# Start offsets for the state-update and output-free semaphores, and the first-trip waits of the raw two-thread kernel

A Trainium2 kernel in raw Bass, reviewed for correctness before it was run.

## The reference

~~~python
import numpy as np
import jax
import jax.numpy as jnp
def _softmax(x, axis=-1):
    return jax.nn.softmax(x, axis=axis)
def _gelu(x):
    return jax.nn.gelu(x, approximate=True)
def _silu(x):
    return jax.nn.silu(x)
def _sigmoid(x):
    return jax.nn.sigmoid(x)
def _layernorm(x, axis=-1, eps=1e-05):
    m = jnp.mean(x, axis=axis, keepdims=True)
    v = jnp.var(x, axis=axis, keepdims=True)
    return (x - m) / jnp.sqrt(v + eps)
def _scatter_add(tgt, idx, src, axis=0):
    return tgt.at[idx].add(src)
def _segment_sum(src, seg, n):
    return jax.ops.segment_sum(src, seg, n)
kernel_name = 'mk_macaron_d2_jaxref_r8_224ec2'
def setup_inputs(seed: int=0):
    np.random.seed(seed)
    _w = jnp.asarray
    def _L0_attn_setup():
        import jax, jax.numpy as jnp
        import numpy as np
        D_MODEL = 128
        STATE_DIM = 16
        BATCH = 32
        SEQ = 256
        def _selective_scan(delta, A, B, C):
            def step(state, inp):
                delta_t, B_t, C_t = inp
                state = jnp.exp(A * delta_t) * state + B_t
                y = jnp.sum(state * C_t, axis=-1)
                return (state, y)
            b = delta.shape[0]
            init = jnp.zeros((b, A.shape[0]), dtype=delta.dtype)
            xs = (jnp.swapaxes(delta, 0, 1), jnp.swapaxes(B, 0, 1), jnp.swapaxes(C, 0, 1))
            _, ys = jax.lax.scan(step, init, xs)
            return jnp.swapaxes(ys, 0, 1)
        key = jax.random.key(seed)
        k_x, k_win, k_bin, k_wout, k_bout = jax.random.split(key, 5)
        proj_dim = 2 * D_MODEL + 3 * STATE_DIM
        x = jax.random.normal(k_x, (BATCH, SEQ, D_MODEL), dtype=jnp.float32)
        W_in = jax.random.normal(k_win, (D_MODEL, proj_dim), dtype=jnp.float32) * 0.02
        b_in = jnp.zeros((proj_dim,), dtype=jnp.float32)
        W_out = jax.random.normal(k_wout, (D_MODEL, D_MODEL), dtype=jnp.float32) * 0.02
        b_out = jnp.zeros((D_MODEL,), dtype=jnp.float32)
        A_log = -jnp.log(jnp.arange(1, STATE_DIM + 1, dtype=jnp.float32))
        return {'x': x, 'W_in': W_in, 'b_in': b_in, 'A_log': A_log, 'W_out': W_out, 'b_out': b_out}
    _L0_attn_in = _L0_attn_setup()
    def _L0_ffn_setup():
        import jax, jax.numpy as jnp
        import numpy as np
        LN_EPS = 1e-05
        def layer_norm(x, g, b):
            mu = jnp.mean(x, axis=-1, keepdims=True)
            var = jnp.mean(jnp.square(x - mu), axis=-1, keepdims=True)
            return (x - mu) * jax.lax.rsqrt(var + LN_EPS) * g + b
        def ternary_quant(w):
            scale = 1.0 / jnp.clip(jnp.mean(jnp.abs(w)), 1e-05)
            wq = jnp.clip(jnp.round(w * scale), -1.0, 1.0) / scale
            return w + jax.lax.stop_gradient(wq - w)
        key = jax.random.key(seed)
        ks = jax.random.split(key, 3)
        dim, hidden = (128, 512)
        B, S = (8, 128)
        x = jax.random.normal(ks[0], (B, S, dim), dtype=jnp.float32)
        w1 = jax.random.normal(ks[1], (hidden, dim), dtype=jnp.float32) * 0.02
        w2 = jax.random.normal(ks[2], (dim, hidden), dtype=jnp.float32) * 0.02
        return {'x': x, 'ln1_g': jnp.ones((dim,), jnp.float32), 'ln1_b': jnp.zeros((dim,), jnp.float32), 'w1': w1, 'b1': jnp.zeros((hidden,), jnp.float32), 'ln2_g': jnp.ones((hidden,), jnp.float32), 'ln2_b': jnp.zeros((hidden,), jnp.float32), 'w2': w2, 'b2': jnp.zeros((dim,), jnp.float32)}
    _L0_ffn_in = _L0_ffn_setup()
    def _L1_attn_setup():
        import jax, jax.numpy as jnp
        import numpy as np
        CHUNK = 32
        key = jax.random.key(seed)
        ks = jax.random.split(key, 8)
        d_model, d_inner, n_state, dt_rank, k = (128, 256, 16, 64, 3)
        B, L = (2, 128)
        s = 0.02
        return {'x': jax.random.normal(ks[0], (B, L, d_model), jnp.float32), 'W_in': jax.random.normal(ks[1], (2 * d_inner, d_model), jnp.float32) * s, 'b_in': jnp.zeros((2 * d_inner,), jnp.float32), 'conv_w': jax.random.normal(ks[2], (d_inner, 1, k), jnp.float32) * s, 'conv_b': jnp.zeros((d_inner,), jnp.float32), 'W_x': jax.random.normal(ks[3], (dt_rank + 2 * n_state, d_inner), jnp.float32) * s, 'W_dt': jax.random.normal(ks[4], (d_inner, dt_rank), jnp.float32) * s, 'b_dt': jnp.zeros((d_inner,), jnp.float32), 'A_log': jax.random.normal(ks[5], (d_inner, n_state), jnp.float32), 'W_out': jax.random.normal(ks[6], (d_model, d_inner), jnp.float32) * s, 'b_out': jnp.zeros((d_model,), jnp.float32)}
    _L1_attn_in = _L1_attn_setup()
    def _L1_ffn_setup():
        import jax, jax.numpy as jnp
        import numpy as np
        B, S, D, H, M, E, K = (8, 256, 128, 256, 64, 8, 2)
        EH = H // 2
        def _layernorm(x, g, b, eps=1e-05):
            mu = jnp.mean(x, axis=-1, keepdims=True)
            var = jnp.var(x, axis=-1, keepdims=True)
            return (x - mu) * jax.lax.rsqrt(var + eps) * g + b
        key = jax.random.key(seed)
        ks = jax.random.split(key, 16)
        sc = lambda *shape: 1.0 / np.sqrt(shape[0])
        return {'inputs_embeds': jax.random.normal(ks[0], (B, S, D), jnp.float32), 'W_enc': jax.random.normal(ks[1], (D, H), jnp.float32) * sc(D), 'b_enc': jnp.zeros((H,), jnp.float32), 'W_s2c': jax.random.normal(ks[2], (H, M), jnp.float32) * sc(H), 'b_s2c': jnp.zeros((M,), jnp.float32), 'Wr': jax.random.normal(ks[3], (M, E), jnp.float32) * sc(M), 'br': jnp.zeros((E,), jnp.float32), 'W1': jax.random.normal(ks[4], (E, M, EH), jnp.float32) * sc(M), 'b1': jnp.zeros((E, EH), jnp.float32), 'W2': jax.random.normal(ks[5], (E, EH, M), jnp.float32) * sc(EH), 'b2': jnp.zeros((E, M), jnp.float32), 'W_c2s': jax.random.normal(ks[6], (M, H), jnp.float32) * sc(M), 'b_c2s': jnp.zeros((H,), jnp.float32), 'W_dec': jax.random.normal(ks[7], (H, D), jnp.float32) * sc(H), 'b_dec': jnp.zeros((D,), jnp.float32), 'ln_g': jnp.ones((D,), jnp.float32), 'ln_b': jnp.zeros((D,), jnp.float32)}
    _L1_ffn_in = _L1_ffn_setup()
    _d = {'L0_attn_x': _L0_attn_in['x'], 'L0_attn_W_in': _L0_attn_in['W_in'], 'L0_attn_b_in': _L0_attn_in['b_in'], 'L0_attn_A_log': _L0_attn_in['A_log'], 'L0_attn_W_out': _L0_attn_in['W_out'], 'L0_attn_b_out': _L0_attn_in['b_out'], 'L0_ffn_ln1_g': _L0_ffn_in['ln1_g'], 'L0_ffn_ln1_b': _L0_ffn_in['ln1_b'], 'L0_ffn_w1': _L0_ffn_in['w1'], 'L0_ffn_b1': _L0_ffn_in['b1'], 'L0_ffn_ln2_g': _L0_ffn_in['ln2_g'], 'L0_ffn_ln2_b': _L0_ffn_in['ln2_b'], 'L0_ffn_w2': _L0_ffn_in['w2'], 'L0_ffn_b2': _L0_ffn_in['b2'], 'L1_attn_W_in': _L1_attn_in['W_in'], 'L1_attn_b_in': _L1_attn_in['b_in'], 'L1_attn_conv_w': _L1_attn_in['conv_w'], 'L1_attn_conv_b': _L1_attn_in['conv_b'], 'L1_attn_W_x': _L1_attn_in['W_x'], 'L1_attn_W_dt': _L1_attn_in['W_dt'], 'L1_attn_b_dt': _L1_attn_in['b_dt'], 'L1_attn_A_log': _L1_attn_in['A_log'], 'L1_attn_W_out': _L1_attn_in['W_out'], 'L1_attn_b_out': _L1_attn_in['b_out'], 'L1_ffn_W_enc': _L1_ffn_in['W_enc'], 'L1_ffn_b_enc': _L1_ffn_in['b_enc'], 'L1_ffn_W_s2c': _L1_ffn_in['W_s2c'], 'L1_ffn_b_s2c': _L1_ffn_in['b_s2c'], 'L1_ffn_Wr': _L1_ffn_in['Wr'], 'L1_ffn_br': _L1_ffn_in['br'], 'L1_ffn_W1': _L1_ffn_in['W1'], 'L1_ffn_b1': _L1_ffn_in['b1'], 'L1_ffn_W2': _L1_ffn_in['W2'], 'L1_ffn_b2': _L1_ffn_in['b2'], 'L1_ffn_W_c2s': _L1_ffn_in['W_c2s'], 'L1_ffn_b_c2s': _L1_ffn_in['b_c2s'], 'L1_ffn_W_dec': _L1_ffn_in['W_dec'], 'L1_ffn_b_dec': _L1_ffn_in['b_dec'], 'L1_ffn_ln_g': _L1_ffn_in['ln_g'], 'L1_ffn_ln_b': _L1_ffn_in['ln_b']}
    _x0 = _d['L0_attn_x']
    _d['L0_attn_x'] = jax.random.normal(jax.random.fold_in(jax.random.key(seed), 1), (8, 512, 128), dtype=_x0.dtype)
    del _x0
    return _d
def reference(L0_attn_x, L0_attn_W_in, L0_attn_b_in, L0_attn_A_log, L0_attn_W_out, L0_attn_b_out, L0_ffn_ln1_g, L0_ffn_ln1_b, L0_ffn_w1, L0_ffn_b1, L0_ffn_ln2_g, L0_ffn_ln2_b, L0_ffn_w2, L0_ffn_b2, L1_attn_W_in, L1_attn_b_in, L1_attn_conv_w, L1_attn_conv_b, L1_attn_W_x, L1_attn_W_dt, L1_attn_b_dt, L1_attn_A_log, L1_attn_W_out, L1_attn_b_out, L1_ffn_W_enc, L1_ffn_b_enc, L1_ffn_W_s2c, L1_ffn_b_s2c, L1_ffn_Wr, L1_ffn_br, L1_ffn_W1, L1_ffn_b1, L1_ffn_W2, L1_ffn_b2, L1_ffn_W_c2s, L1_ffn_b_c2s, L1_ffn_W_dec, L1_ffn_b_dec, L1_ffn_ln_g, L1_ffn_ln_b):
    def _L0_attn_ref(x, W_in, b_in, A_log, W_out, b_out):
        import jax, jax.numpy as jnp
        import numpy as np
        D_MODEL = 128
        STATE_DIM = 16
        BATCH = 32
        SEQ = 256
        def _selective_scan(delta, A, B, C):
            def step(state, inp):
                delta_t, B_t, C_t = inp
                state = jnp.exp(A * delta_t) * state + B_t
                y = jnp.sum(state * C_t, axis=-1)
                return (state, y)
            b = delta.shape[0]
            init = jnp.zeros((b, A.shape[0]), dtype=delta.dtype)
            xs = (jnp.swapaxes(delta, 0, 1), jnp.swapaxes(B, 0, 1), jnp.swapaxes(C, 0, 1))
            _, ys = jax.lax.scan(step, init, xs)
            return jnp.swapaxes(ys, 0, 1)
        xz = jnp.einsum('bsd,dp->bsp', x, W_in) + b_in
        d, n = (D_MODEL, STATE_DIM)
        xm = xz[..., :d]
        z = xz[..., d:2 * d]
        Bm = xz[..., 2 * d:2 * d + n]
        Cm = xz[..., 2 * d + n:2 * d + 2 * n]
        delta = jax.nn.softplus(xz[..., 2 * d + 2 * n:])
        A = -jnp.exp(A_log)
        y = _selective_scan(delta, A, Bm, Cm)
        y = y[..., None] * jax.nn.gelu(z, approximate=False)
        return jnp.einsum('bsd,de->bse', y, W_out) + b_out
    def _L0_ffn_ref(x, ln1_g, ln1_b, w1, b1, ln2_g, ln2_b, w2, b2):
        import jax, jax.numpy as jnp
        import numpy as np
        LN_EPS = 1e-05
        def layer_norm(x, g, b):
            mu = jnp.mean(x, axis=-1, keepdims=True)
            var = jnp.mean(jnp.square(x - mu), axis=-1, keepdims=True)
            return (x - mu) * jax.lax.rsqrt(var + LN_EPS) * g + b
        def ternary_quant(w):
            scale = 1.0 / jnp.clip(jnp.mean(jnp.abs(w)), 1e-05)
            wq = jnp.clip(jnp.round(w * scale), -1.0, 1.0) / scale
            return w + jax.lax.stop_gradient(wq - w)
        h = layer_norm(x, ln1_g, ln1_b)
        h = jnp.einsum('bsd,hd->bsh', h, ternary_quant(w1)) + b1
        h = jax.nn.gelu(h, approximate=False)
        h = layer_norm(h, ln2_g, ln2_b)
        out = jnp.einsum('bsh,dh->bsd', h, ternary_quant(w2)) + b2
        return out
    def _L1_attn_ref(x, W_in, b_in, conv_w, conv_b, W_x, W_dt, b_dt, A_log, W_out, b_out):
        import jax, jax.numpy as jnp
        import numpy as np
        CHUNK = 32
        Bsz, L, _ = x.shape
        d_inner, n_state = A_log.shape
        dt_rank = W_dt.shape[1]
        k = conv_w.shape[-1]
        xr = x @ W_in.T + b_in
        xc, res = jnp.split(xr, 2, axis=-1)
        h = jnp.transpose(xc, (0, 2, 1))
        h = jax.lax.conv_general_dilated(h, conv_w, window_strides=(1,), padding=[(k - 1, 0)], dimension_numbers=('NCH', 'OIH', 'NCH'), feature_group_count=d_inner)
        h = h + conv_b[None, :, None]
        u = jax.nn.silu(jnp.transpose(h, (0, 2, 1)))
        xp = u @ W_x.T
        dlt, Bm, Cm = jnp.split(xp, [dt_rank, dt_rank + n_state], axis=-1)
        delta = jax.nn.softplus(dlt @ W_dt.T + b_dt)
        A = -jnp.exp(A_log)
        dA = jnp.exp(jnp.einsum('bld,dn->bldn', delta, A))
        dBu = jnp.einsum('bld,bln,bld->bldn', delta, Bm, u)
        nc = L // CHUNK
        dA_c = dA.reshape(Bsz, nc, CHUNK, d_inner, n_state).transpose(2, 0, 1, 3, 4)
        dBu_c = dBu.reshape(Bsz, nc, CHUNK, d_inner, n_state).transpose(2, 0, 1, 3, 4)
        C_c = Cm.reshape(Bsz, nc, CHUNK, n_state).transpose(2, 0, 1, 3)
        def step(carry, inp):
            a, bu, c = inp
            carry = a * carry + bu
            y = jnp.einsum('bkdn,bkn->bkd', carry, c)
            return (carry, y)
        init = jnp.zeros((Bsz, nc, d_inner, n_state), x.dtype)
        _, ys = jax.lax.scan(step, init, (dA_c, dBu_c, C_c))
        y = ys.transpose(1, 2, 0, 3).reshape(Bsz, L, d_inner)
        y = y * jax.nn.silu(res)
        return y @ W_out.T + b_out
    def _L1_ffn_ref(inputs_embeds, W_enc, b_enc, W_s2c, b_s2c, Wr, br, W1, b1, W2, b2, W_c2s, b_c2s, W_dec, b_dec, ln_g, ln_b):
        import jax, jax.numpy as jnp
        import numpy as np
        B, S, D, H, M, E, K = (8, 256, 128, 256, 64, 8, 2)
        EH = H // 2
        def _layernorm(x, g, b, eps=1e-05):
            mu = jnp.mean(x, axis=-1, keepdims=True)
            var = jnp.var(x, axis=-1, keepdims=True)
            return (x - mu) * jax.lax.rsqrt(var + eps) * g + b
        b, s, d = inputs_embeds.shape
        spikes_enc = jax.nn.sigmoid(inputs_embeds @ W_enc + b_enc)
        flat = spikes_enc.reshape(b * s, -1)
        cont = flat @ W_s2c + b_s2c
        probs = jax.nn.softmax(cont @ Wr + br, axis=-1)
        topk_w, topk_idx = jax.lax.top_k(probs, K)
        topk_w = topk_w / jnp.sum(topk_w, axis=-1, keepdims=True)
        gate = jnp.sum(jax.nn.one_hot(topk_idx, E, dtype=cont.dtype) * topk_w[..., None], axis=1)
        h = jax.nn.relu(jnp.einsum('tm,emh->eth', cont, W1) + b1[:, None, :])
        y = jnp.einsum('eth,ehm->etm', h, W2) + b2[:, None, :]
        expert_out = jnp.einsum('etm,te->tm', y, gate)
        spikes_moe = jax.nn.sigmoid(expert_out @ W_c2s + b_c2s)
        spikes_moe = spikes_moe.reshape(b, s, -1)
        decoded = spikes_moe @ W_dec + b_dec
        return _layernorm(decoded, ln_g, ln_b)
    x = L0_attn_x
    x = x + 0.5 * _L0_ffn_ref(_layernorm(x, axis=-1), L0_ffn_ln1_g, L0_ffn_ln1_b, L0_ffn_w1, L0_ffn_b1, L0_ffn_ln2_g, L0_ffn_ln2_b, L0_ffn_w2, L0_ffn_b2)
    x = x + _L0_attn_ref(_layernorm(x, axis=-1), L0_attn_W_in, L0_attn_b_in, L0_attn_A_log, L0_attn_W_out, L0_attn_b_out)
    x = x + 0.5 * _L0_ffn_ref(_layernorm(x, axis=-1), L0_ffn_ln1_g, L0_ffn_ln1_b, L0_ffn_w1, L0_ffn_b1, L0_ffn_ln2_g, L0_ffn_ln2_b, L0_ffn_w2, L0_ffn_b2)
    x = x + 0.5 * _L1_ffn_ref(_layernorm(x, axis=-1), L1_ffn_W_enc, L1_ffn_b_enc, L1_ffn_W_s2c, L1_ffn_b_s2c, L1_ffn_Wr, L1_ffn_br, L1_ffn_W1, L1_ffn_b1, L1_ffn_W2, L1_ffn_b2, L1_ffn_W_c2s, L1_ffn_b_c2s, L1_ffn_W_dec, L1_ffn_b_dec, L1_ffn_ln_g, L1_ffn_ln_b)
    x = x + _L1_attn_ref(_layernorm(x, axis=-1), L1_attn_W_in, L1_attn_b_in, L1_attn_conv_w, L1_attn_conv_b, L1_attn_W_x, L1_attn_W_dt, L1_attn_b_dt, L1_attn_A_log, L1_attn_W_out, L1_attn_b_out)
    x = x + 0.5 * _L1_ffn_ref(_layernorm(x, axis=-1), L1_ffn_W_enc, L1_ffn_b_enc, L1_ffn_W_s2c, L1_ffn_b_s2c, L1_ffn_Wr, L1_ffn_br, L1_ffn_W1, L1_ffn_b1, L1_ffn_W2, L1_ffn_b2, L1_ffn_W_c2s, L1_ffn_b_c2s, L1_ffn_W_dec, L1_ffn_b_dec, L1_ffn_ln_g, L1_ffn_ln_b)
    return x
_drawn_inputs = setup_inputs
def setup_inputs(seed=0):
    import zlib
    import numpy as np
    out = dict(_drawn_inputs(seed))
    spreads = {'L0_attn_b_in': (0.0, 0.1),
     'L0_attn_b_out': (0.0, 0.1),
     'L0_ffn_ln1_g': (1.0, 0.2),
     'L0_ffn_ln1_b': (0.0, 0.407),
     'L0_ffn_b1': (0.0, 0.1),
     'L0_ffn_ln2_g': (1.0, 0.2),
     'L0_ffn_ln2_b': (0.0, 0.361),
     'L0_ffn_b2': (0.0, 0.1),
     'L1_attn_b_in': (0.0, 0.8),
     'L1_attn_conv_b': (0.0, 0.8),
     'L1_attn_b_dt': (0.0, 0.8),
     'L1_attn_b_out': (0.0, 0.8),
     'L1_ffn_b_enc': (0.0, 1.722),
     'L1_ffn_b_s2c': (0.0, 0.395),
     'L1_ffn_br': (0.0, 0.292),
     'L1_ffn_b1': (0.0, 0.456),
     'L1_ffn_b2': (0.0, 0.335),
     'L1_ffn_b_c2s': (0.0, 0.1),
     'L1_ffn_b_dec': (0.0, 0.1),
     'L1_ffn_ln_g': (1.0, 0.2),
     'L1_ffn_ln_b': (0.0, 0.1)}
    factors = {'L0_attn_A_log': 3.371,
     'L1_attn_W_in': 8.0,
     'L1_attn_conv_w': 8.0,
     'L1_attn_W_x': 8.0,
     'L1_attn_W_dt': 8.0,
     'L1_attn_A_log': 8.0,
     'L1_attn_W_out': 8.0}
    for name, (base, spread) in spreads.items():
        noise = np.random.default_rng([zlib.crc32(name.encode()), seed]).standard_normal(out[name].shape)
        drawn = base * np.exp(spread * noise) if base else spread * noise
        out[name] = jnp.asarray(drawn.astype(out[name].dtype))
    for name, factor in factors.items():
        out[name] = (out[name] * factor).astype(out[name].dtype)
    return out
~~~

## The kernel before

This version passed the check below.

Parts that the change does not touch are left out, as marked.

~~~python
import numpy as np
import concourse.bass as bass
from concourse import mybir
from contextlib import ExitStack
BATCH, SEQ, D = 8, 512, 128
P = 128
TILES = SEQ // P
HIDDEN = 512
HC = HIDDEN // P
STATES = 16
ENC = 256
EC = ENC // P
MOE = 64
EXPERTS = 8
EH = 128
INNER = 256
IC = INNER // P
RANK = 64
CHUNK = 32
TAPS = 3
EPS = 1e-5
F32 = mybir.dt.float32
BF16 = mybir.dt.bfloat16
ALU = mybir.AluOpType
ACT = mybir.ActivationFunctionType
AX = mybir.AxisListType.X
class Signal:
    def __init__(self, sem, per):
        self.sem, self.per = sem, per
    def at(self, i, n):
        return i * self.per + n
class Chain:
    def __init__(self, eng, sem, per, i):
        self.eng, self.sem, self.per, self.i, self.n = eng, sem, per, i, 0
    def add(self, ins):
        ins.then_inc(self.sem, 1)
        self.n += 1
    def wait(self):
        self.eng.wait_ge(self.sem, self.i * self.per + self.n)
def build(nc, A, out):
    ctx = ExitStack()
    with ctx:
        def sb(name, shape, dt=F32):
            return ctx.enter_context(nc.sbuf_tensor(name, shape, dt))
        def pb(name, shape, dt=F32):
            return ctx.enter_context(nc.psum_tensor(name, shape, dt))
        def sem(name):
            return ctx.enter_context(nc.semaphore(name))
        ident = sb("ident", [P, P])
        ones = sb("ones", [P, P])
        mean512 = sb("mean512", [P, P])
        neg_half = sb("neg_half", [P, TILES])
        earlier = sb("earlier", [P, EXPERTS, EXPERTS])
        sel = sb("sel", [96, 2 * STATES, P], BF16)
        columns = sb("vectors", [P, N_COLUMNS])
        ln2g, ln2b, b1, b_enc, b_c2s, mb_in, m_cb, mb_dt = (
            columns[:, at:at + n] for at, n in zip(COLUMNS_AT, COLUMNS.values()))
        w1 = sb("w1", [P, HIDDEN])
        w2 = sb("w2", [P, HC, P + 2])
        qs = sb("qs", [P, 8])
        ln1g = sb("ln1g", [P, 1])
        ln1b = sb("ln1b", [P, 1])
        bias2 = sb("bias2", [P, D])
        aw_z = sb("aw_z", [P, D])
        aw_s = sb("aw_s", [P, 96])
        ab_z = sb("ab_z", [P, 1])
        ab_s = sb("ab_s", [96, 1])
        aA = sb("aA", [96, 1])
        aw_o = sb("aw_o", [P, D])
        ab_o = sb("ab_o", [P, D])
        w_enc = sb("w_enc", [P, ENC])
        w_s2c = sb("w_s2c", [P, EC, MOE])
        b_s2c = sb("b_s2c", [MOE, 1])
        w_r = sb("w_r", [MOE + 1, EXPERTS])
        w_e1 = sb("w_e1", [MOE + 1, EXPERTS, EH])
        w_e2 = sb("w_e2", [P, EXPERTS, MOE])
        b_e2 = sb("b_e2", [MOE, EXPERTS])
        w_c2s = sb("w_c2s", [MOE + EXPERTS, ENC])
        w_dec = sb("w_dec", [P, EC, D])
        b_dec = sb("b_dec", [P, D])
        mlng = sb("mlng", [P, D])
        mlnb = sb("mlnb", [P, D])
        mw_in = sb("mw_in", [P, 2 * INNER])
        m_cw = sb("m_cw", [P, IC, TAPS])
        mw_x = sb("mw_x", [P, IC, RANK + 2 * STATES])
        mw_dt = sb("mw_dt", [RANK, INNER])
        mA = sb("mA", [P, IC, STATES])
        mw_o = sb("mw_o", [P, IC, D])
        mb_o = sb("mb_o", [P, D])
        loads = sem("loads")
        iota_done = sem("iota_done")
        pool_const = sem("pool_const")
        dve_setup = sem("dve_setup")
        act_setup = sem("act_setup")
        pe_setup = sem("pe_setup")
        class Thread:
            def __init__(self, n, lns, moes, ffns, updates, wide):
                self.n = n
                self.he = wide
                self.x = sb(n + "x", [P, TILES, D])
                self.xp = sb(n + "xp", [P, TILES, D])
                self.st = sb(n + "st", [P, TILES, 6])
                self.mv = sb(n + "mv", [P, TILES, 2])
                self.vv = sb(n + "vv", [P, TILES])
                self.rs = sb(n + "rs", [P, TILES])
                self.z = sb(n + "z", [P, TILES, D])
                self.zT = sb(n + "zT", [P, SEQ])
                self.ps = [pb(f"{n}ps{k}", [P, 512]) for k in range(2)]
                self.po = [pb(f"{n}po{k}", [P, 512]) for k in range(2)]
                norms = lns + moes + ffns
                self.var = Signal(sem(n + "var"), norms)
                self.rstd = Signal(sem(n + "rstd"), norms)
                self.xpre = Signal(sem(n + "xpre"), lns)
                self.x_new = Signal(sem(n + "x_new"), updates)
                self.zn = Signal(sem(n + "zn"), lns * TILES)
                self.zt_ps = Signal(sem(n + "zt_ps"), lns)
                self.zt = Signal(sem(n + "zt"), lns)
                self.s1 = sb(n + "s1", [P, EC, SEQ])
                self.cont = sb(n + "cont", [MOE + 1, SEQ])
                self.lg = sb(n + "lg", [P, TILES, EXPERTS])
                self.mx = sb(n + "mx", [P, TILES])
                self.ex = sb(n + "ex", [P, TILES, EXPERTS])
                self.cmp = sb(n + "cmp", [P, TILES, EXPERTS, EXPERTS])
                self.eq = sb(n + "eq", [P, TILES, EXPERTS, EXPERTS])
                self.rk = sb(n + "rk", [P, TILES, EXPERTS])
                self.sm = sb(n + "sm", [P, TILES])
                self.eo = sb(n + "eo", [P, TILES, MOE + EXPERTS])
                self.gy = sb(n + "gy", [P, EXPERTS, MOE])
                self.eoT = sb(n + "eoT", [MOE + EXPERTS, SEQ])
                self.dd = sb(n + "dd", [P, TILES, D])
                self.enc_ps = Signal(sem(n + "enc_ps"), moes * EC)
                self.s1r = Signal(sem(n + "s1r"), moes * EC)
                self.cont_ps = Signal(sem(n + "cont_ps"), moes)
                self.contr = Signal(sem(n + "contr"), moes)
                self.route_ps = Signal(sem(n + "route_ps"), moes)
                self.lgr = Signal(sem(n + "lgr"), moes)
                self.exr = Signal(sem(n + "exr"), moes)
                self.he_ps = Signal(sem(n + "he_ps"), moes * EXPERTS)
                self.her = Signal(sem(n + "her"), moes * EXPERTS)
                self.ye_ps = Signal(sem(n + "ye_ps"), moes * TILES)
                self.yer = Signal(sem(n + "yer"), moes * TILES)
                self.eor = Signal(sem(n + "eor"), moes)
                self.eoT_ps = Signal(sem(n + "eoT_ps"), moes)
                self.eoTr = Signal(sem(n + "eoTr"), moes)
                self.c2s_ps = Signal(sem(n + "c2s_ps"), moes * EC)
                self.s2r = Signal(sem(n + "s2r"), moes * EC)
                self.dec_ps = Signal(sem(n + "dec_ps"), moes)
                self.ddn = Signal(sem(n + "ddn"), moes)
                self.ddg = Signal(sem(n + "ddg"), moes)
        fwide = sb("fwide", [P, EXPERTS, SEQ])
        bwide = sb("bwide", [P, EXPERTS, SEQ])
        FR = Thread("f_", 4, 1, 2, 3, fwide)
        BK = Thread("b_", 2, 1, 0, 2, bwide)
        w1q, tmp, tmp2 = FR.s1[:, 0, :], BK.s1[:, 0, :], BK.s1[:, 1, :]
        w2q = FR.s1[:, 1, :].rearrange("p (c d) -> p c d", c=HC)
        xin = sb("xin", [P, TILES, D])
        hT = fwide[:, 0:HC, :]
        sq = fwide[:, HC:2 * HC, :]
# ... lines 159 to 187 left out
        g4 = sb("g4", [P, IC, SEQ])
        dlt = sb("dlt", [RANK, SEQ])
        bc = sb("bc", [96, 3, SEQ])
        bch = sb("bch", [96, 2, SEQ], BF16)
        bc3 = sb("bc3", [96, SEQ], BF16)
        dab = sb("dab", [P, IC, SEQ])
        dex = sb("dex", [P, IC, SEQ])
        cth = dex
        delta = sb("delta", [P, IC, SEQ])
        du = cv[:, 1, :, :]
        dA = sb("dA", [P, 2, IC * SEQ])
        bbc = sb("bbc", [P, 2, SEQ])
        dbu = sb("dbu", [P, 2, IC * SEQ])
        hs = bwide[:, 0:4, :].rearrange("p (b c) t -> p b (c t)", b=2)
        hc = bwide[:, 4:8, :].rearrange("p (b c) t -> p b (c t)", b=2)
        yg = u2
        xo = sb("xo", [P, TILES, D])
        handed = Signal(sem("handed"), 1)
        min_ps = Signal(sem("min_ps"), 2 * IC)
        min_r = Signal(sem("min_r"), 2 * IC)
        rth_r = Signal(sem("rth_r"), 1)
        cv_r = Signal(sem("cv_r"), 1)
        cth_r = Signal(sem("cth_r"), 1)
        u2_r = Signal(sem("u2_r"), 1)
        mx_ps = Signal(sem("mx_ps"), 1)
        dlt_r = Signal(sem("dlt_r"), 1)
        bcf_r = Signal(sem("bcf_r"), 1)
        bc3_r = Signal(sem("bc3_r"), 3)
        mdt_ps = Signal(sem("mdt_ps"), IC)
        mrelu_r = Signal(sem("mrelu_r"), IC)
        mabs_r = Signal(sem("mabs_r"), IC)
        mln_r = Signal(sem("mln_r"), 1)
        delta_r = Signal(sem("delta_r"), 1)
        du_r = Signal(sem("du_r"), 1)
        dA_r = Signal(sem("dA_r"), STATES)
        bbc_ps = Signal(sem("bbc_ps"), STATES)
        bbc_r = Signal(sem("bbc_r"), STATES)
        cbc_ps = Signal(sem("cbc_ps"), STATES)
        dbu_r = Signal(sem("dbu_r"), STATES)
        hs_r = Signal(sem("hs_r"), STATES)
        hc_r = Signal(sem("hc_r"), STATES)
        sum_ps = Signal(sem("sum_ps"), STATES)
        yg_r = Signal(sem("yg_r"), 1)
        mo_ps = Signal(sem("mo_ps"), 1)
        xo_free = Signal(sem("xo_free"), 16)
        dve_f, dve_b = sem("dve_f"), sem("dve_b")
        act_f, act_b = sem("act_f"), sem("act_b")
        block = ctx.enter_context(nc.Block())
        row = lambda ap: ap.rearrange("(a n) -> a n", a=1)
        col = lambda ap: ap.rearrange("(p a) -> p a", a=1)
        tiles = lambda ap: ap.rearrange("(q p) d -> p q d", p=P)
        NLOADS = [0]
        @block.sync
        def _(sp):
            def load(dst, src):
                sp.dma_start(dst, src).then_inc(loads, 16)
                NLOADS[0] += 1
            load(w1[:, :], A["w1T"])
            load(tmp2[:, :], A["w2T"])
            load(columns[:, :], A["columns"])
            load(ln1g[:, :], col(A["L0_ffn_ln1_g"]))
            load(ln1b[:, :], col(A["L0_ffn_ln1_b"]))
            load(bias2[:, :], row(A["L0_ffn_b2"]).broadcast_to([P, D]))
            load(aw_z[:, :], A["L0_attn_W_in"][:, D:2 * D])
            load(ab_z[:, :], col(A["L0_attn_b_in"][D:2 * D]))
            load(aw_o[:, :], A["L0_attn_W_out"])
            load(ab_o[:, :], row(A["L0_attn_b_out"]).broadcast_to([P, D]))
            load(w_enc[:, :], A["L1_ffn_W_enc"])
            load(w_s2c[:, :, :], A["L1_ffn_W_s2c"].rearrange("(c p) m -> p c m", p=P))
            load(b_s2c[:, :], col(A["L1_ffn_b_s2c"]))
            load(w_r[0:MOE, :], A["L1_ffn_Wr"])
            load(w_r[MOE:MOE + 1, :], row(A["L1_ffn_br"]))
            load(w_e1[0:MOE, :, :], A["L1_ffn_W1"].rearrange("e m h -> m e h"))
            load(w_e1[MOE:MOE + 1, :, :], A["L1_ffn_b1"].rearrange("(a e) h -> a e h", a=1))
            load(w_e2[:, :, :], A["L1_ffn_W2"].rearrange("e h m -> h e m"))
            load(b_e2[:, :], A["moe_b2T"])
            load(w_c2s[0:MOE, :], A["L1_ffn_W_c2s"])
            load(w_dec[:, :, :], A["L1_ffn_W_dec"].rearrange("(c p) d -> p c d", p=P))
            load(b_dec[:, :], row(A["L1_ffn_b_dec"]).broadcast_to([P, D]))
            load(mlng[:, :], row(A["L1_ffn_ln_g"]).broadcast_to([P, D]))
            load(mlnb[:, :], row(A["L1_ffn_ln_b"]).broadcast_to([P, D]))
            load(mw_in[:, :], A["mamba_W_inT"])
            load(m_cw[:, :, :], A["L1_attn_conv_w"].rearrange("(c p) a k -> p c (a k)", p=P))
            load(mw_x[:, :, :], A["mamba_W_xT"].rearrange("(c p) m -> p c m", p=P))
            load(mw_dt[:, :], A["mamba_W_dtT"])
            load(mA[:, :, :], A["L1_attn_A_log"].rearrange("(c p) n -> p c n", p=P))
            load(mw_o[:, :, :], A["mamba_W_outT"].rearrange("(c p) d -> p c d", p=P))
            load(mb_o[:, :], row(A["L1_attn_b_out"]).broadcast_to([P, D]))
            sp.wait_ge(pool_const, 1)
            for k in range(3):
                at, of = 32 * k, 2 * D + STATES * k
                load(aw_s[:, at:at + STATES], A["L0_attn_W_in"][:, of:of + STATES])
                load(ab_s[at:at + STATES, :], col(A["L0_attn_b_in"][of:of + STATES]))
            load(aA[64:64 + STATES, :], col(A["L0_attn_A_log"]))
            assert NLOADS[0] == N_LOADS
            sp.dma_start(xin[:, :, :], tiles(A["L0_attn_x"][0, :, :])).then_inc(x_in.sem, 16)
            with sp.Fori(1, BATCH) as i:
                sp.wait_ge(FR.x_new.sem, FR.x_new.at(i - 1, 1))
                sp.dma_start(xin[:, :, :], tiles(A["L0_attn_x"][i, :, :])).then_inc(x_in.sem, 16)
                sp.wait_ge(BK.x_new.sem, BK.x_new.at(i, 0))
                sp.dma_start(tiles(out[i - 1, :, :]), xo[:, :, :]).then_inc(xo_free.sem, 16)
            sp.wait_ge(BK.x_new.sem, BK.x_new.at(BATCH, 0))
            sp.dma_start(tiles(out[BATCH - 1, :, :]), xo[:, :, :]).then_inc(xo_free.sem, 16)
            sp.wait_ge(xo_free.sem, 16 * BATCH)
        @block.gpsimd
        def _(pool):
            n = [0]
            def step(ins):
                ins.then_inc(iota_done, 1)
                n[0] += 1
                pool.wait_ge(iota_done, n[0])
            step(pool.memset(ab_s[:, :], 0.0))
            step(pool.memset(aA[:, :], 0.0))
            pool.memset(aw_s[:, :], 0.0).then_inc(pool_const, 1)
            pool.wait_ge(pool_const, 1)
            step(pool.memset(ones[:, :], 1.0))
            step(pool.memset(mean512[:, :], 1.0 / HIDDEN))
            step(pool.memset(neg_half[:, :], -0.5))
            step(pool.memset(xc[:, :, 0:TAPS - 1], 0.0))
            step(pool.memset(FR.cont[MOE:MOE + 1, :], 1.0))
            step(pool.memset(BK.cont[MOE:MOE + 1, :], 1.0))
            for k in range(2):
                starts = dA[:, k, :].rearrange("p (c t) -> p c t", t=CHUNK)[:, :, 0:1]
                step(pool.memset(starts, 0.0))
            step(pool.memset(ident[:, :], 0.0))
            step(pool.affine_select(out=ident[:, :], in_=ident[:, :], compare_op=ALU.not_equal, fill=1.0,
                                    base=0, pattern=[[-1, P]], channel_multiplier=1))
            step(pool.memset(earlier[:, :, :], 0.0))
            step(pool.affine_select(out=earlier[:, :, :], in_=earlier[:, :, :], compare_op=ALU.is_ge, fill=1.0,
                                    base=0, pattern=[[-1, EXPERTS], [1, EXPERTS]], channel_multiplier=0))
            step(pool.memset(sel[:, :, :], 0.0))
            for piece in range(3):
                step(pool.affine_select(out=sel[:, :, :], in_=sel[:, :, :], compare_op=ALU.not_equal, fill=1.0,
                                        base=-32 * piece, pattern=[[-1, 2 * STATES], [0, P]],
                                        channel_multiplier=1))
            pool.memset(w2[:, :, P:P + 2], 1.0 / HIDDEN).then_inc(pool_const, 1)
            pool.wait_ge(dve_setup, 2)
            def rstd(T, i, k, src, dst):
                pool.wait_ge(T.var.sem, T.var.at(i, k + 1))
                pool.tensor_tensor(out=dst, in0=src, in1=neg_half[:, :], op=ALU.pow).then_inc(T.rstd.sem, 1)
            def pre_add(T, i, l, x, bias, after):
                after()
                b = bias[:, :].rearrange("p (a d) -> p a d", a=1).broadcast_to([P, TILES, D])
                pool.tensor_tensor(out=T.xp[:, :, :], in0=x[:, :, :], in1=b,
                                   op=ALU.add).then_inc(T.xpre.sem, 1)
            def front(i):
                T = FR
                pre_add(T, i, 0, xin, bias2, lambda: (pool.wait_ge(x_in.sem, x_in.at(i, 16)),
                                                      pool.wait_ge(T.x_new.sem, T.x_new.at(i, 0))))
                rstd(T, i, 0, T.vv[:, :], T.rs[:, :])
                rstd(T, i, 1, fvar[:, :], frs[:, :])
                pre_add(T, i, 1, T.x, ab_o, lambda: pool.wait_ge(T.x_new.sem, T.x_new.at(i, 1)))
                rstd(T, i, 2, T.vv[:, :], T.rs[:, :])
                pre_add(T, i, 2, T.x, bias2, lambda: pool.wait_ge(T.x_new.sem, T.x_new.at(i, 2)))
                rstd(T, i, 3, T.vv[:, :], T.rs[:, :])
                rstd(T, i, 4, fvar[:, :], frs[:, :])
                pre_add(T, i, 3, T.x, mlnb, lambda: pool.wait_ge(T.x_new.sem, T.x_new.at(i, 3)))
                rstd(T, i, 5, T.vv[:, :], T.rs[:, :])
                moe(T, i, 6)
            def moe(T, i, k):
                rstd(T, i, k, T.vv[:, :], T.rs[:, :])
                pool.wait_ge(T.ddn.sem, T.ddn.at(i, 1))
                g = mlng[:, :].rearrange("p (a d) -> p a d", a=1).broadcast_to([P, TILES, D])
                pool.tensor_tensor(out=T.dd[:, :, :], in0=T.dd[:, :, :], in1=g,
                                   op=ALU.mult).then_inc(T.ddg.sem, 1)
            def back(i):
                T = BK
                pre_add(T, i, 0, T.x, mb_o, lambda: (pool.wait_ge(handed.sem, handed.at(i, 1)),
                                                     pool.wait_ge(T.x_new.sem, T.x_new.at(i, 0))))
                rstd(T, i, 0, T.vv[:, :], T.rs[:, :])
                pool.wait_ge(du_r.sem, du_r.at(i, 1))
                for n_ in range(STATES):
                    b = n_ % 2
                    pool.wait_ge(bbc_r.sem, bbc_r.at(i, n_ + 1))
                    pool.wait_ge(hs_r.sem, hs_r.at(i, max(n_ - 1, 0)))
                    in1 = bbc[:, b, :].rearrange("p (a t) -> p a t", a=1).broadcast_to([P, IC, SEQ])
                    pool.tensor_tensor(out=dbu[:, b, :].rearrange("p (c t) -> p c t", c=IC),
                                       in0=du[:, :, :], in1=in1, op=ALU.mult).then_inc(dbu_r.sem, 1)
                pre_add(T, i, 1, T.x, mlnb, lambda: pool.wait_ge(T.x_new.sem, T.x_new.at(i, 1)))
                rstd(T, i, 1, T.vv[:, :], T.rs[:, :])
                moe(T, i, 2)
            with pool.Fori(0, BATCH) as i:
                front(i)
                back(i)
        @block.vector
        def _(dve):
            n = [0]
            def step(ins):
                ins.then_inc(dve_f, 1)
                n[0] += 1
                dve.wait_ge(dve_f, n[0])
            dve.wait_ge(loads, 16 * N_LOADS)
            dve.wait_ge(pool_const, 2)
            w2v = tmp2[:, :]
            dve.wait_ge(pe_setup, 2)
            for k, w in enumerate((w1[:, :], w2v)):
                q = qs[:, 4 * k:4 * k + 4]
                step(dve.tensor_scalar(out=q[:, 0:1], in0=FR.ps[k][:, 0:1], scalar1=1.0 / (D * HIDDEN),
                                       scalar2=1e-5, op0=ALU.mult, op1=ALU.max))
                step(dve.reciprocal(out=q[:, 1:2], in_=q[:, 0:1]))
                step(dve.tensor_scalar(out=tmp[:, :], in0=w, scalar1=q[:, 1:2], scalar2=-0.5,
                                       op0=ALU.mult, op1=ALU.is_lt))
                step(dve.tensor_scalar(out=w, in0=w, scalar1=q[:, 1:2], scalar2=0.5,
                                       op0=ALU.mult, op1=ALU.is_gt))
                step(dve.tensor_tensor(out=w, in0=w, in1=tmp[:, :], op=ALU.subtract))
                dst = w1q[:, :] if k == 0 else w2q[:, :, :].rearrange("p c d -> p (c d)")
                step(dve.tensor_scalar(out=dst, in0=w, scalar1=q[:, 0:1], scalar2=None, op0=ALU.mult))
            step(dve.tensor_scalar(out=w1[:, :], in0=w1q[:, :], scalar1=ln1g[:, 0:1], scalar2=None, op0=ALU.mult))
            for c in range(HC):
                step(dve.tensor_scalar(out=w2[:, c, 0:P], in0=w2q[:, c, :], scalar1=ln2g[:, c:c + 1],
                                       scalar2=None, op0=ALU.mult))
                step(dve.tensor_scalar(out=tmp[:, c * P:(c + 1) * P], in0=w2q[:, c, :],
                                       scalar1=ln2b[:, c:c + 1], scalar2=None, op0=ALU.mult))
            for a in (b_enc[:, :], w_s2c[:, :, :], b_c2s[:, :], w_dec[:, :, :], mlng[:, :], mlnb[:, :],
                      mw_x[:, :, :]):
                step(dve.tensor_scalar(out=a, in0=a, scalar1=0.5, scalar2=None, op0=ALU.mult))
            step(dve.tensor_scalar(out=mw_o[:, :, :], in0=mw_o[:, :, :], scalar1=0.25, scalar2=None, op0=ALU.mult))
            dve.wait_ge(act_setup, 4)
            step(dve.tensor_scalar(out=mA[:, :, :], in0=mA[:, :, :], scalar1=-1.0, scalar2=None, op0=ALU.mult))
            step(dve.tensor_scalar(out=aA[:, :], in0=aA[:, :], scalar1=-1.0, scalar2=None, op0=ALU.mult))
            dve.memset(qs[:, 3:4], 0.0).then_inc(dve_setup, 1)
            dve.wait_ge(pe_setup, 3)
            for c in range(HC):
                step(dve.tensor_tensor(out=w2[:, c, 0:P], in0=w2[:, c, 0:P], in1=FR.po[0][:, 0:P],
                                       op=ALU.subtract))
            step(dve.tensor_tensor(out=bias2[:, :], in0=bias2[:, :], in1=FR.po[0][:, P:2 * P], op=ALU.add))
            step(dve.tensor_scalar(out=bias2[:, :], in0=bias2[:, :], scalar1=0.5, scalar2=None, op0=ALU.mult))
            step(dve.tensor_tensor(out=b1[:, :], in0=b1[:, :], in1=FR.po[0][:, 2 * P:2 * P + HC], op=ALU.add))
            step(dve.tensor_tensor(out=b_dec[:, :], in0=b_dec[:, :], in1=FR.po[1][:, 0:P], op=ALU.add))
            step(dve.tensor_tensor(out=b_s2c[:, :], in0=b_s2c[:, :], in1=FR.po[1][0:MOE, P:P + 1], op=ALU.add))
            step(dve.tensor_copy(out=w_c2s[MOE:MOE + EXPERTS, :], in_=FR.ps[1][0:EXPERTS, 0:ENC]))
            dve.memset(qs[:, 3:4], 0.0).then_inc(dve_setup, 1)
            SET = n[0]
            def norm(T, ch, i, l, k, x, double, sig=None):
                for q in range(TILES):
                    ch.add(dve.bn_stats(out=T.st[:, q, :], in_=x[:, q, :]))
                ch.wait()
                dve.memset(T.vv[:, 0:1], 0.0)
                for q in range(TILES):
                    ch.add(dve.bn_aggr(out=T.mv[:, q, :], in_=T.st[:, q, :]))
                ch.wait()
                s1, s2 = (1.0 + EPS, EPS * EPS) if double else (1.0, EPS)
                dve.tensor_scalar(out=T.vv[:, :], in0=T.mv[:, :, 1], scalar1=s1, scalar2=s2,
                                  op0=ALU.mult, op1=ALU.add).then_inc(T.var.sem, 1)
                dve.wait_ge(T.rstd.sem, T.rstd.at(i, k + 1))
                for q in range(TILES):
                    ins = dve.tensor_scalar(out=(T.z if sig is None else T.dd)[:, q, :], in0=x[:, q, :],
                                            scalar1=T.mv[:, q, 0:1], scalar2=T.rs[:, q:q + 1],
                                            op0=ALU.subtract, op1=ALU.mult)
                    if sig is None:
                        ins.then_inc(T.zn.sem, 1)
                    elif q < TILES - 1:
                        ch.add(ins)
                    else:
                        ins.then_inc(sig.sem, 1)
            def ffn(ch, i, f, l, k, x, x_ready):
                T = FR
                x_ready()
                norm(T, ch, i, l, k, x, True)
                for c in range(HC):
                    dve.wait_ge(h_r.sem, h_r.at(i, f * HC + c + 1))
                    dve.tensor_tensor(out=sq[:, c, :], in0=hT[:, c, :], in1=hT[:, c, :],
                                      op=ALU.mult).then_inc(sq_r.sem, 1)
                dve.wait_ge(fo_ps.sem, fo_ps.at(i, f + 1))
                for b in range(2):
                    stat = T.po[b][:, :].rearrange("p (q n) -> p q n", q=2)[:, :, P:P + 2]
                    ch.add(dve.tensor_copy(out=fs[:, b, :, :], in_=stat))
                ch.wait()
                mean = fs[:, :, :, 0]
                ch.add(dve.tensor_tensor(out=fvar[:, :].rearrange("p (b q) -> p b q", b=2), in0=mean, in1=mean,
                                         op=ALU.mult))
                ch.wait()
                ch.add(dve.scalar_tensor_tensor(out=fvar[:, :].rearrange("p (b q) -> p b q", b=2),
                                                in0=fs[:, :, :, 1], scalar=EPS,
                                                in1=fvar[:, :].rearrange("p (b q) -> p b q", b=2),
                                                op0=ALU.add, op1=ALU.subtract))
                ch.wait()
                dve.tensor_scalar(out=fvar[:, :], in0=fvar[:, :], scalar1=EPS, scalar2=None,
                                  op0=ALU.max).then_inc(T.var.sem, 1)
                dve.wait_ge(T.rstd.sem, T.rstd.at(i, k + 2))
                ch.add(dve.tensor_scalar(out=frs[:, :], in0=frs[:, :], scalar1=0.5, scalar2=None, op0=ALU.mult))
                ch.wait()
                dve.wait_ge(T.xpre.sem, T.xpre.at(i, l + 1))
                for q in range(TILES):
# ... lines 472 to 476 left out
                    else:
                        ins.then_inc(T.x_new.sem, 1)
            def attn(ch, i):
                T = FR
                dve.wait_ge(T.x_new.sem, T.x_new.at(i, 1))
                norm(T, ch, i, 1, 2, T.x, False)
                R = slice(64, 64 + STATES)
                dve.wait_ge(bcd_r.sem, bcd_r.at(i, 1))
                dve.wait_ge(aln_r.sem, aln_r.at(i, 1))
                dve.scalar_tensor_tensor(out=adt[R, 2, :], in0=bcd[R, :], scalar=0.0, in1=adt[R, 1, :],
                                         op0=ALU.max, op1=ALU.add).then_inc(adelta_r.sem, 1)
                dve.wait_ge(adA_r.sem, adA_r.at(i, 1))
                ch.add(dve.tensor_tensor_scan(out=ah[32:32 + STATES, :], data0=adA[:, :], data1=bcd[0:STATES, :],
# ... lines 490 to 497 left out
                for q in range(TILES):
# ... lines 499 to 503 left out
                    else:
                        ins.then_inc(T.x_new.sem, 1)
            def moe(T, ch, i, l, k, dst, dst_sem, free):
                dve.wait_ge(T.x_new.sem, T.x_new.at(i, l))
                norm(T, ch, i, l, k, T.x, False)
                dve.wait_ge(T.cont_ps.sem, T.cont_ps.at(i, 1))
# ... lines 510 to 573 left out
            def front(i):
                ch = Chain(dve, dve_f, DVE_F, i)
                ch.n = SET
                T = FR
# ... lines 578 to 580 left out
                attn(ch, i)
                ffn(ch, i, 1, 2, 3, T.x, lambda: dve.wait_ge(T.x_new.sem, T.x_new.at(i, 2)))
                def free():
                    dve.wait_ge(BK.x_new.sem, BK.x_new.at(i, 0))
                moe(T, ch, i, 3, 5, BK.x, handed, free)
                assert ch.n - SET == DVE_F, ch.n - SET
            def back(i):
                ch = Chain(dve, dve_b, DVE_B, i)
                T = BK
# ... lines 590 to 616 left out
                R = slice(64, 96)
# ... lines 618 to 627 left out
                for c in range(IC):
                    dve.wait_ge(mabs_r.sem, mabs_r.at(i, c + 1))
                    dve.tensor_scalar(out=delta[:, c, :], in0=T.ps[c][:, :], scalar1=mb_dt[:, c:c + 1],
                                      scalar2=0.0, op0=ALU.add, op1=ALU.max).then_inc(mrelu_r.sem, 1)
                dve.wait_ge(mln_r.sem, mln_r.at(i, 1))
                dve.wait_ge(mrelu_r.sem, mrelu_r.at(i, IC))
# ... lines 634 to 638 left out
                def read_out(n_):
                    b = n_ % 2
                    dve.wait_ge(cbc_ps.sem, cbc_ps.at(i, n_ + 1))
                    dve.wait_ge(hs_r.sem, hs_r.at(i, n_ + 1))
                    if n_ >= 2:
                        dve.wait_ge(sum_ps.sem, sum_ps.at(i, n_ - 1))
# ... lines 645 to 648 left out
                for n_ in range(STATES):
# ... lines 650 to 654 left out
                    dve.tensor_tensor_scan(out=hs[:, b, :], data0=dA[:, b, :], data1=dbu[:, b, :],
                                           initial=0.0, op0=ALU.mult, op1=ALU.add).then_inc(hs_r.sem, 1)
                    if n_ >= 1:
                        read_out(n_ - 1)
# ... lines 659 to 668 left out
                dve.tensor_tensor(out=T.x[:, :, :], in0=T.ps[0][:, :].rearrange("p (q d) -> p q d", q=TILES),
                                  in1=T.xp[:, :, :], op=ALU.add).then_inc(T.x_new.sem, 1)
                def free():
                    dve.wait_ge(xo_free.sem, xo_free.at(i, 0))
                moe(T, ch, i, 1, 1, xo, T.x_new, free)
                assert ch.n == DVE_B, ch.n
            with dve.Fori(0, BATCH) as i:
                front(i)
                back(i)
        @block.scalar
        def _(act):
# ... lines 680 to 690 left out
            def ffn(i, f, l):
                act.preload_act_table(ACT.Gelu)
                zt(FR, i, l)
                for c in range(HC):
                    act.wait_ge(h_ps.sem, h_ps.at(i, f * HC + c + 1))
                    act.activation(out=hT[:, c, :], in_=FR.ps[(c + 1) % 2][:, :], func=ACT.Gelu,
                                   bias=b1[:, c:c + 1]).then_inc(h_r.sem, 1)
            def attn(i):
                T = FR
                R = slice(64, 64 + STATES)
# ... lines 701 to 739 left out
            def front(i):
                ffn(i, 0, 0)
                attn(i)
                ffn(i, 1, 2)
                moe(FR, i, 3)
            def back(i):
                T = BK
# ... lines 747 to 770 left out
                for n_ in range(STATES):
# ... lines 772 to 776 left out
                    if n_ >= 2:
                        act.wait_ge(hs_r.sem, hs_r.at(i, n_ - 1))
                    for c in range(IC):
                        dst = dA[:, b, c * SEQ:(c + 1) * SEQ].rearrange("p (k t) -> p k t", t=CHUNK)[:, :, 1:]
# ... lines 781 to 787 left out
                moe(T, i, 1)
            with act.Fori(0, BATCH) as i:
                front(i)
                back(i)
        @block.tensor
        def _(pe):
            pe.wait_ge(pool_const, 2)
            for k in range(2):
                pe.wait_ge(act_setup, k + 1)
                pe.matmul(FR.ps[k][:, 0:1], lhsT=ones[:, :], rhs=qs[:, 4 * k + 2:4 * k + 3],
                          start=True, stop=True).then_inc(pe_setup, 1)
            pe.wait_ge(dve_setup, 1)
            def total(dst, lhs, rhs, m):
                for c in range(m):
                    last = pe.matmul(dst, lhsT=lhs(c), rhs=rhs(c), start=(c == 0), stop=(c == m - 1))
                return last
            total(FR.po[0][:, 0:P], lambda c: mean512[:, :], lambda c: w2[:, c, 0:P], HC)
            total(FR.po[0][:, P:2 * P], lambda c: ones[:, :], lambda c: tmp[:, c * P:(c + 1) * P], HC)
            for j in range(HC):
                pe.matmul(FR.po[0][:, 2 * P + j:2 * P + j + 1], lhsT=w1q[:, j * P:(j + 1) * P], rhs=ln1b[:, :],
                          start=True, stop=True)
            total(FR.po[1][:, 0:P], lambda c: ones[:, :], lambda c: w_dec[:, c, :], EC)
            total(FR.po[1][0:MOE, P:P + 1], lambda c: w_s2c[:, c, :], lambda c: ones[:, 0:1], EC)
            pe.matmul(FR.ps[1][0:EXPERTS, 0:ENC], lhsT=b_e2[:, :], rhs=w_c2s[0:MOE, :],
                      start=True, stop=True).then_inc(pe_setup, 1)
            pe.wait_ge(dve_setup, 2)
# ... lines 814 to 819 left out
            def ffn(i, f, l):
                T = FR
# ... lines 822 to 838 left out
            def attn(i):
                T = FR
# ... lines 841 to 898 left out
            def front(i):
                ffn(i, 0, 0)
                attn(i)
                ffn(i, 1, 2)
                moe(FR, i, 3)
            def back(i):
                T = BK
# ... lines 906 to 947 left out
                last.then_inc(mo_ps.sem, 1)
                pe.wait_ge(T.x_new.sem, T.x_new.at(i, 1))
                moe(T, i, 1)
            with pe.Fori(0, BATCH) as i:
                front(i)
                back(i)
N_LOADS = 31 + 7
COLUMNS = {"L0_ffn_ln2_g": HC, "L0_ffn_ln2_b": HC, "L0_ffn_b1": HC, "L1_ffn_b_enc": EC, "L1_ffn_b_c2s": EC,
           "L1_attn_b_in": 2 * IC, "L1_attn_conv_b": IC, "L1_attn_b_dt": IC}
COLUMNS_AT = [sum(list(COLUMNS.values())[:k]) for k in range(len(COLUMNS))]
N_COLUMNS = sum(COLUMNS.values())
DVE_F, DVE_B = 79, 52
ACT_F, ACT_B = 2, 1 + STATES
def kernel(**inputs):
# ... lines 962 to 975 left out
    A = {k: nc.dram_tensor(k, v.shape, F32, kind="ExternalInput").ap() for k, v in a.items()}
    out = nc.dram_tensor("out", (BATCH, SEQ, D), F32, kind="ExternalOutput").ap()
    build(nc, A, out)
    r = run_bass_kernel_spmd(nc, [a], core_ids=[0])
    return r.results[0]["out"]
~~~

## The change

Waits that mean "the previous trip has finished" came out as a wait for zero on the first trip. The change gives `Signal` a `start` value and sets it to 1 for both `x_new` semaphores and for `xo_free`. The Vector engine adds that 1 once after its setup, so every such wait has a positive target. The GpSimd loop that builds `dbu` drops its zero-offset wait on `hs_r` for the first two states and keeps it from the third state on.

~~~diff
--- before.py
+++ after.py
@@ -24,12 +24,12 @@
 ALU = mybir.AluOpType
 ACT = mybir.ActivationFunctionType
 AX = mybir.AxisListType.X
 class Signal:
-    def __init__(self, sem, per):
-        self.sem, self.per = sem, per
+    def __init__(self, sem, per, start=0):
+        self.sem, self.per, self.start = sem, per, start
     def at(self, i, n):
-        return i * self.per + n
+        return i * self.per + n + self.start
 class Chain:
     def __init__(self, eng, sem, per, i):
         self.eng, self.sem, self.per, self.i, self.n = eng, sem, per, i, 0
     def add(self, ins):
@@ -110,9 +110,9 @@
                 norms = lns + moes + ffns
                 self.var = Signal(sem(n + "var"), norms)
                 self.rstd = Signal(sem(n + "rstd"), norms)
                 self.xpre = Signal(sem(n + "xpre"), lns)
-                self.x_new = Signal(sem(n + "x_new"), updates)
+                self.x_new = Signal(sem(n + "x_new"), updates, 1)
                 self.zn = Signal(sem(n + "zn"), lns * TILES)
                 self.zt_ps = Signal(sem(n + "zt_ps"), lns)
                 self.zt = Signal(sem(n + "zt"), lns)
                 self.s1 = sb(n + "s1", [P, EC, SEQ])
@@ -228,9 +228,9 @@
         hc_r = Signal(sem("hc_r"), STATES)
         sum_ps = Signal(sem("sum_ps"), STATES)
         yg_r = Signal(sem("yg_r"), 1)
         mo_ps = Signal(sem("mo_ps"), 1)
-        xo_free = Signal(sem("xo_free"), 16)
+        xo_free = Signal(sem("xo_free"), 16, 1)
         dve_f, dve_b = sem("dve_f"), sem("dve_b")
         act_f, act_b = sem("act_f"), sem("act_b")
         block = ctx.enter_context(nc.Block())
         row = lambda ap: ap.rearrange("(a n) -> a n", a=1)
@@ -287,9 +287,9 @@
                 sp.wait_ge(BK.x_new.sem, BK.x_new.at(i, 0))
                 sp.dma_start(tiles(out[i - 1, :, :]), xo[:, :, :]).then_inc(xo_free.sem, 16)
             sp.wait_ge(BK.x_new.sem, BK.x_new.at(BATCH, 0))
             sp.dma_start(tiles(out[BATCH - 1, :, :]), xo[:, :, :]).then_inc(xo_free.sem, 16)
-            sp.wait_ge(xo_free.sem, 16 * BATCH)
+            sp.wait_ge(xo_free.sem, xo_free.at(BATCH, 0))
         @block.gpsimd
         def _(pool):
             n = [0]
             def step(ins):
@@ -358,9 +358,10 @@
                 pool.wait_ge(du_r.sem, du_r.at(i, 1))
                 for n_ in range(STATES):
                     b = n_ % 2
                     pool.wait_ge(bbc_r.sem, bbc_r.at(i, n_ + 1))
-                    pool.wait_ge(hs_r.sem, hs_r.at(i, max(n_ - 1, 0)))
+                    if n_ >= 2:
+                        pool.wait_ge(hs_r.sem, hs_r.at(i, n_ - 1))
                     in1 = bbc[:, b, :].rearrange("p (a t) -> p a t", a=1).broadcast_to([P, IC, SEQ])
                     pool.tensor_tensor(out=dbu[:, b, :].rearrange("p (c t) -> p c t", c=IC),
                                        in0=du[:, :, :], in1=in1, op=ALU.mult).then_inc(dbu_r.sem, 1)
                 pre_add(T, i, 1, T.x, mlnb, lambda: pool.wait_ge(T.x_new.sem, T.x_new.at(i, 1)))
@@ -417,8 +418,10 @@
             step(dve.tensor_tensor(out=b_s2c[:, :], in0=b_s2c[:, :], in1=FR.po[1][0:MOE, P:P + 1], op=ALU.add))
             step(dve.tensor_copy(out=w_c2s[MOE:MOE + EXPERTS, :], in_=FR.ps[1][0:EXPERTS, 0:ENC]))
             dve.memset(qs[:, 3:4], 0.0).then_inc(dve_setup, 1)
             SET = n[0]
+            for sig in (FR.x_new, BK.x_new, xo_free):
+                dve.sem_inc(sig.sem, sig.start)
             def norm(T, ch, i, l, k, x, double, sig=None):
                 for q in range(TILES):
                     ch.add(dve.bn_stats(out=T.st[:, q, :], in_=x[:, q, :]))
                 ch.wait()
~~~

## The check

The check is the build for the chip, then a run in the instruction-level simulator with its race detector on. The run must end, and the outputs must be finite and agree with the reference within bounds. The ways it can end:

A. it passes
B. a data race: two accesses to the same memory (SBUF, PSUM or DRAM) that nothing orders, a PSUM bank conflict among them
C. a semaphore race: a wait that different increments can meet, or an increment or clear that is not ordered with a wait and can change what the wait sees
D. deadlock or hang: instructions wait on each other for ever, whether the build finds the cycle, the simulator stops, or the run times out
E. NaN or inf turns up in an output or on the way
F. wrong values: finite, but they differ from the reference by more than the check allows
G. a read of memory that was never written or still holds another tile's data, or an access out of bounds
H. the build refuses the kernel: no space, an operand or instruction that the hardware rules do not allow, or a check of the builder such as low-precision accumulation
I. the chip stops the program with an error

## The review, before the run

**Offset arithmetic.** `at` now returns `i * self.per + n + self.start`, and `start` is 0 for every signal except `FR.x_new`, `BK.x_new` and `xo_free`. All visible waits on those three go through `at`. The one literal, `16 * BATCH`, became `xo_free.at(BATCH, 0)` = 129, which is 1 + 8·16. `FR.x_new` gets 1 + 3 per trip and ends at 25. `BK.x_new` gets 1 + 2 per trip and ends at 17, which is `BK.x_new.at(BATCH, 0)`. In trip 0 a wait such as `at(0, 1)` on `FR.x_new` is for 2, reached by the seed plus the first update. No wait is one short or one long.

**Liveness.** `dve.sem_inc(sig.sem, sig.start)` stands in straight-line Vector code after the second `dve_setup` increment and before the loop. No visible setup code on another engine waits on these three. GpSimd's first wait on `FR.x_new.at(0, 0)` = 1 comes after `pool.wait_ge(dve_setup, 2)`. The Vector engine's own `free()` waits, `BK.x_new.at(0, 0)` and `xo_free.at(0, 0)`, follow the seed in its program. No cycle appears.

**Order of the seed against later increments.**
- `FR.x_new`: GpSimd waits for 1 before the first `pre_add`. The first update waits on `T.xpre`, so the seed precedes it.
- `BK.x_new`: the Vector engine waits for 1 in the front `moe`, before any back update.
- `xo_free`: the Vector engine waits for 1 before it writes `xo`. The first output DMA waits for `BK.x_new.at(1, 0)` = 3, which follows that write.

**DMA semaphore with an odd base.** This place deserves the least trust. The Trainium skill's page "DMA: Bandwidth & Descriptors" advises dedicating a semaphore to DMA, having it at 0 at first use and waiting for multiples of 16. `xo_free` now starts at 1 and is awaited at 16·i + 1.

The arithmetic still holds. Only one output DMA is in flight, because the next needs a new `xo`, and writing that needs `xo_free.at(i, 0)`. With base 1, the value 17 requires all 16 increments of the first DMA, so no partial completion can meet it. What remains is whether a build rule or the detector objects to mixing a Vector increment with DMA increments. Each DMA still adds 16, and nothing shown refuses the mix.

**Removed `hs_r` wait.** For `n_` = 0 and 1 the old wait was for 16·i: every scan of the previous trip had finished reading `dbu`. GpSimd's last wait inside that trip's state loop, at `n_` = 15, covers only 14 scans. The reads by scans 14 and 15 therefore need another edge before `dbu[:, 0, :]` and `dbu[:, 1, :]` are overwritten.

That edge exists. `read_out(n_)` contains `dve.wait_ge(hs_r.sem, hs_r.at(i, n_ + 1))`, and the last call waits for all 16 scans. The call for state 15 is in omitted lines, but the 16 per-state sums need it. After it the Vector engine performs the `T.x` update that raises `x_new`. GpSimd waits for that update in `pre_add(T, i, 1, ...)` through `T.x_new.at(i, 1)`, before it ends the trip. The next trip's `du_r.at(i, 1)` is a second, later edge from the Vector engine. Both are real waits, so the order does not lean on same-engine completion.

Inside a trip, `n_ >= 2` waits for n_−1 scans, so scan n_−2 on the same half has finished. That is the old value.

**Other state.** The `xin` reload waits `FR.x_new.at(i - 1, 1)`, which still means the first update of the preceding trip. The `xo` store still waits for both back updates. `Chain` counts, `SET`, `DVE_F` and `DVE_B` do not count `sem_inc`, so the asserts hold. Shapes, dtypes, PSUM use and numerics are untouched, and no new buffer is read.

**Residual.** The `sem_inc` call form, and omitted lines that might hold a literal count on these semaphores.

Chances: A 0.82, B 0.03, C 0.05, D 0.03, E 0.005, F 0.01, G 0.005, H 0.045, I 0.005.
Forecast: A

## The result

The version passed the check.

## Which parts matter

Each of these was run through the same check:

- the change without its part at lines 291 to 291 (from `sp.wait_ge(xo_free.sem, 16 * BATCH)`) of the kernel before: failed with a semaphore race ("SemaphoreRace: SP (I-1982) waits for semaphore $199 xo_free >= 128, which can be met part-way through SP (I-122) (incremented it to 129): on hardware the wait may pass before all of it has landed.")
- the change without its part at lines 362 to 362 (from `pool.wait_ge(hs_r.sem, hs_r.at(i, max(n_ - 1, 0)))`) of the kernel before: passed the check

## Why

**The output-free semaphore.** `xo_free` is raised only by the seed `dve.sem_inc(sig.sem, sig.start)`, which adds 1, and by the eight stores of `xo`, which add 16 each. Its final value is 1 + 8·16 = 129. The last wait, `sp.wait_ge(xo_free.sem, xo_free.at(BATCH, 0))`, asks for 8·16 + 0 + 1 = 129, which needs every increment of the last store.

The run with the old line `sp.wait_ge(xo_free.sem, 16 * BATCH)` kept decides this place. It failed with a semaphore race: the wait for 128 "can be met part-way through SP (I-122) (incremented it to 129)". Before the last store the count is 1 + 7·16 = 113, and 15 of its 16 increments bring it to 128. So the program could end with part of the last `out` tile not yet landed. In the kernel before, with base 0, the same 128 was exact.

The waits inside the loop moved by themselves. The Vector engine's `xo_free.at(i, 0)` is 16·i + 1: 1 in trip 0, which the seed alone meets, and 17 in trip 1, which takes the whole first store. Only one store is in flight at a time. SP issues the next one after `BK.x_new.at(i, 0)`, and the `moe` that raises it writes `xo` behind `xo_free.at(i, 0)`.

**The state-update semaphores.** `FR.x_new` ends at 1 + 8·3 = 25 and `BK.x_new` at 1 + 8·2 = 17. All waits printed on them use `at`, so targets and counts rise by the same 1. SP's `FR.x_new.at(i - 1, 1)` is 2 for `i` = 1: the seed plus the first update, as intended.

The seed is needed for progress. GpSimd's first `pre_add` waits for `T.x_new.at(i, 0)` = 1, and only after that does it raise `T.xpre`. The Vector engine's first `ffn` waits for `T.xpre.at(i, l + 1)`, and only after that does it raise `FR.x_new`. Without the seed GpSimd would hold `xpre` and `rstd` while waiting for 1, and the Vector engine would wait for `rstd`, ahead of its wait for `xpre`; neither could move. This was not run.

**The dropped wait on `hs_r`.** The old line waited for 16·i at `n_` = 0 and 1. The run that keeps the old line also passed, so both forms are accepted and this part is not what makes the version pass. The wait can go because GpSimd, before it leaves the trip, waits for `T.x_new.at(i, 1)` on the back thread. The Vector engine raises that count after the state loop. The `read_out` calls printed in the loop wait for `hs_r.at(i, n_ + 1)` and cover the first 15 scans; the call for state 15 is in omitted lines, and the 16 per-state sums behind the update need it. So every scan that reads `dbu` has finished before GpSimd writes `dbu` in the next trip. From `n_` = 2 on, `hs_r.at(i, n_ - 1)` equals the old `max(n_ - 1, 0)` target.

**Not settled.** No run leaves out the seed, or the offset of any one signal. The kernel before, which had the zero waits of the first trip, passed the check, so no run shows that they cost anything. Nor does any run remove the longer chain through `x_new` that replaces the old `hs_r` wait.

## On a chip

The skill page "DMA: Bandwidth & Descriptors" says a DMA semaphore must be 0 at its first DMA use, and that it is to be dedicated and awaited in multiples of 16; the change departs from this, since the Vector engine also raises `xo_free`, which stands at 1 before the first store and is awaited at 16·i + 1. By the same page's account of 16 increments per DMA the full count still means all data landed, but no chip run is shown.

## The review in hindsight

The forecast was right. What decided it was finding the one target that did not pass through `at`: "The one literal, `16 * BATCH`, became `xo_free.at(BATCH, 0)` = 129". Together with "the value 17 requires all 16 increments of the first DMA" this is the kind of count that the left-out run bears out for the last wait; no run lowers the 17.

The review checked the literal as a matter of counts and did not work out the other case, where 128 would be met by 15 of the last store's 16 increments. It called the odd base the place deserving least trust, and that is where the one part shown to be necessary lies.

The trace of the dropped `hs_r` wait also stands. It found the edge through `T.x_new.at(i, 1)`, and both forms of that line passed.

## What to carry to other kernels

When a semaphore gets a starting offset, look for every wait with a literal target as well as those built by the helper. A target that is too low by 1 on a DMA semaphore does not hang; it can be met when 15 of the 16 increments have landed, and here the race detector reported it. When a wait that spans loop trips is dropped, name the other wait that still carries the order from the last reader to the next writer.
